# A change to a kernel

A Trainium2 kernel in Tile. Each change is traced through the code before it is run; then its result is given, and at the end why.

## The kernel

This version passes the check below.

~~~python
from contextlib import ExitStack
import concourse.bass as bass
import concourse.tile as tile
from concourse import mybir
from concourse.masks import make_identity
from concourse._compat import with_exitstack
F32 = mybir.dt.float32
I32 = mybir.dt.int32
AF = mybir.ActivationFunctionType
ALU = mybir.AluOpType
AX = mybir.AxisListType
ET = mybir.EngineType
PSUM = bass.MemoryType.PSUM
EPS = 1e-5
HEADS = 16
DH = 64
BIG = 3.0e38
@with_exitstack
def kernel_body(
    ctx: ExitStack,
    tc: tile.TileContext,
    x: bass.AP,
    lat_ctx: bass.AP,
    g_xattn: bass.AP,
    g_ffn: bass.AP,
    ln_m_g: bass.AP,
    ln_m_b: bass.AP,
    ln_l_g: bass.AP,
    ln_l_b: bass.AP,
    wq: bass.AP,
    wkv: bass.AP,
    wout: bass.AP,
    gate_w: bass.AP,
    w1: bass.AP,
    b1: bass.AP,
    w2: bass.AP,
    b2: bass.AP,
    out: bass.AP,
):
    nc = tc.nc
    P = 128
    B, S, D = x.shape
    SC = lat_ctx.shape[1]
    INNER = wq.shape[1]
    E, _, FF = w1.shape
    KD = D // P
    NF = FF // P
    NP = HEADS // 2
    CC = 3
    CP = SC // CC
    NK = SC + S
    T = B * S
    CAP = T
    PADS = E * CAP
    NSLOT = 2 * T // P + E - 1
    NE = 6
    NB = 3
    SURE = NSLOT - 3
    AHEAD = 4
    C = D + 4
    TS = T // P
    SB = P // 16
    assert S == P - P // SB and B % SB == 0
    groups = [4] * 6 + [2, 2]
    begin = [sum(groups[:g]) for g in range(len(groups))]
    group = [(g, j) for g, n in enumerate(groups) for j in range(n)]
    chunks = [(c * CP, CP) for c in range(CC)] + [(SC, S)]
    NCK = 4
    KC = (NK + NCK - 1) // NCK
    NKP = NCK * KC
    keys = [(c * KC, min(KC, NK - c * KC)) for c in range(NCK)]
    def ended(b):
        return (SB - 1) * (b // SB) + b % SB - 1 if b % SB else None
    NG = NP // 2
    outf = out.rearrange("b s d -> (b s) d")
    xf = x.rearrange("b s d -> (b s) d")
    const = ctx.enter_context(tc.tile_pool(name="const", bufs=1))
    dram = ctx.enter_context(tc.tile_pool(name="dram", bufs=1, space=bass.MemoryType.DRAM))
    xg = dram.tile([E * CAP + P, C], F32, name="xg")
    b1d = dram.tile([E, P, NF], F32, name="b1d")
    gwd = dram.tile([E, D], F32, name="gwd")
    ident = const.tile([P, P], F32, name="ident")
    make_identity(nc, ident)
    nhalf = const.tile([P, 4], F32, name="nhalf")
    nc.gpsimd.memset(nhalf, -0.5)
    rank = const.tile([P, E], F32, name="rank")
    for e in range(E):
        nc.gpsimd.memset(rank[:, e : e + 1], float(E - e))
    eoff = const.tile([P, E], F32, name="eoff")
    for e in range(E):
        nc.gpsimd.memset(eoff[:, e : e + 1], float(e * CAP))
    ones = const.tile([P, P], F32, name="ones")
    nc.gpsimd.memset(ones, 1.0)
    before = const.tile([P, P], F32, name="before")
    nc.gpsimd.memset(before, 1.0)
    nc.gpsimd.affine_select(
        out=before,
        in_=before,
        pattern=[[1, P]],
        compare_op=ALU.is_gt,
        fill=0.0,
        base=0,
        channel_multiplier=-1,
    )
    tok = const.tile([P, TS], I32, name="tok")
    nc.gpsimd.iota(tok, pattern=[[P, TS]], base=0, channel_multiplier=1)
    pad = const.tile([P, C], F32, name="pad")
    nc.gpsimd.memset(pad, 0.0)
    nc.gpsimd.iota(
        pad[:, D + 1 : D + 2].bitcast(I32), pattern=[[0, 1]], base=0, channel_multiplier=1
    )
    tokf = const.tile([P, 2], F32, name="tokf")
    nc.vector.tensor_copy(tokf, tok[:, :2])
    slot = const.tile([P, P], F32, name="slot")
    nc.gpsimd.iota(
        slot, pattern=[[1, P]], base=0, channel_multiplier=0, allow_small_or_imprecise_dtypes=True
    )
    row = const.tile([P, 1], F32, name="row")
    nc.gpsimd.iota(
        row, pattern=[[0, 1]], base=0, channel_multiplier=P, allow_small_or_imprecise_dtypes=True
    )
    sums = {
        tag: [const.tile([P, E + 4], F32, name=f"sums{tag}_{n}") for n in range(4)] for tag in "ab"
    }
    for tag in "ab":
        for n in range(4):
            nc.gpsimd.memset(sums[tag][n], 0.0)
    lg = const.tile([P, TS, E], F32, name="lg")
    macc = const.tile([P, E], F32, name="macc")
    nc.gpsimd.memset(macc, 0.0)
    tg = const.tile([P, 3], F32, name="tg")
    gw_sb = const.tile([P, E, D], F32, name="gw_sb")
    lnT = const.tile([P, 4 * KD], F32, name="lnT")
    b1T = const.tile([P, E * NF], F32, name="b1T")
    def fill(n):
        q = CAP // P
        rows = xg[n * CAP : (n + 1) * CAP, :].rearrange("(q p) c -> p q c", p=P)
        nc.sync.dma_start(rows, pad.unsqueeze(1).to_broadcast([P, q, C]))
    if True:
        at = ctx
        mp = at.enter_context(tc.tile_pool(name="map", bufs=1))
        wp = at.enter_context(tc.tile_pool(name="wattn", bufs=1))
        small = at.enter_context(tc.tile_pool(name="small", bufs=3))
        proj = at.enter_context(tc.tile_pool(name="proj", bufs=2))
        rows = at.enter_context(tc.tile_pool(name="rows", bufs=2))
        rt = at.enter_context(tc.tile_pool(name="rt", bufs=2))
        soft = at.enter_context(tc.tile_pool(name="soft", bufs=2))
        ps_m = at.enter_context(tc.tile_pool(name="ps_m", bufs=4, space=PSUM))
        ps_s = at.enter_context(tc.tile_pool(name="ps_s", bufs=2, space=PSUM))
        ends, soon = ExitStack(), ExitStack()
        kvp = ends.enter_context(tc.tile_pool(name="kvp", bufs=2))
        qk = ends.enter_context(tc.tile_pool(name="qk", bufs=2))
        wkvp = ends.enter_context(tc.tile_pool(name="wkvp", bufs=1))
        io = soon.enter_context(tc.tile_pool(name="io", bufs=3, side="right"))
        wqp = soon.enter_context(tc.tile_pool(name="wqp", bufs=1, side="right"))
        lnrows = wqp.tile([4 * KD, P], F32, name="lnrows")
        b1rows = wqp.tile([E * NF, P], F32, name="b1rows")
        wq_sb = wqp.tile([P, KD, INNER], F32, name="wq_sb")
        half = INNER // 2
        w11, w12, w22, s1, s2, s3, s4 = (
            wkvp.tile([P, 2, half], F32, name=f"wkv_{n}")
            for n in ("11", "12", "22", "s1", "s2", "s3", "s4")
        )
        wo_sb = wp.tile([P, NP, D], F32, name="wo_sb")
        xin, cin = {}, {}
        kvT, tT, qT, kT, vv = {}, {}, {}, {}, {}
        outT, lat = {}, {}
        def load(b):
            xin[b] = io.tile([S, 1, D], F32, tag="xin", name=f"xin_{b}", bufs=4)
            nc.sync.dma_start(xin[b][:, 0, :], x[b])
            cin[b] = io.tile([CP, CC, D], F32, tag="cin", name=f"cin_{b}")
            rows = lat_ctx[b].rearrange("(p c) d -> p c d", c=CC)
            for lo, hi in ((0, S), (S, CP)):
                nc.sync.dma_start(cin[b][lo:hi], rows[lo:hi])
        def stat(st, mv, c, src):
            nc.vector.bn_stats(st[:, c, :], src)
            nc.vector.bn_aggr(mv[:, c, :], st[:, c, :])
        def ln_parts(b):
            st = small.tile([CP, CC + 1, 6], F32, tag="stc", name=f"stc_{b}")
            mv = small.tile([CP, CC + 1, 2], F32, tag="mvc", name=f"mvc_{b}")
            rs = small.tile([CP, CC + 1], F32, tag="rsc", name=f"rsc_{b}")
            def latents():
                stat(st[:S], mv[:S], CC, xin[b][:, 0, :])
                gp = nc.gpsimd
                ve = small.tile([CP, CC + 1], F32, tag="vec", name=f"vec_{b}")
                gp.tensor_scalar(ve[:, :CC], mv[:, :CC, 1], EPS, None, ALU.add)
                gp.tensor_tensor(rs[:, :CC], ve[:, :CC], nhalf[:CP, :CC], ALU.pow)
                v, e = mv[:S, CC, 1:2], ve[:S, CC:]
                gp.tensor_scalar(e, v, 1.0 + EPS, EPS * EPS, ALU.mult, ALU.add)
                gp.tensor_tensor(rs[:S, CC:], e, nhalf[:S, :1], ALU.pow)
            def apply(dst, src, rows, c, r):
                nc.vector.tensor_scalar(
                    dst, src, mv[:rows, c, 0:1], rs[:rows, r : r + 1], ALU.subtract, ALU.mult
                )
            def latents_apply():
                lat[b] = io.tile([S, 1, D], F32, tag="lat", name=f"lat_{b}", bufs=2)
                apply(lat[b][:, 0, :], xin[b][:, 0, :], S, CC, CC)
            first = [lambda c=c: stat(st, mv, c, cin[b][:, c, :]) for c in range(CC)]
            then = [
                lambda c=c: apply(cin[b][:, c, :], cin[b][:, c, :], CP, c, c) for c in range(CC)
            ]
            return first + [latents], then + [latents_apply]
        def turn(b, k, eng=None):
            if b % 2 == 0 and k == 0:
                kvT[b // 2] = kvp.tile([P, KD, 2, NKP], F32, tag="kvT", name=f"kvT_{b}")
                nc.gpsimd.memset(kvT[b // 2][:, :, :, NK:], 0.0)
            ps = ps_m.tile([P, 512], F32, tag="m", name=f"ps_turn_{b}_{k}")
            for c, (o, n) in enumerate(chunks):
                src = cin[b][:, c, :] if c < CC else lat[b][:, 0, :]
                nc.tensor.transpose(
                    ps[:, o : o + n], src[:, k * P : (k + 1) * P], ident[:n, :n]
                )
            dst = kvT[b // 2][:, k, b % 2, :]
            for lo, hi, v in ((0, SC, 0), (SC, NK, 2)):
                bias = lnT[:, (v + 1) * KD + k : (v + 1) * KD + k + 1]
                scale = lnT[:, v * KD + k : v * KD + k + 1]
                if eng is None:
                    nc.scalar.activation(
                        dst[:, lo:hi], ps[:, lo:hi], AF.Identity, bias=bias, scale=scale
                    )
                else:
                    eng.tensor_scalar(dst[:, lo:hi], ps[:, lo:hi], scale, bias, ALU.mult, ALU.add)
        def q_unit(g, i):
            qT[g, i] = qk.tile([P, 2, S], F32, tag="qT", name=f"qT_{g}_{i}", bufs=6)
            ps = ps_m.tile([P, 2, S], F32, tag="m", name=f"ps_q_{g}_{i}")
            for k in range(KD):
                nc.tensor.matmul(
                    ps,
                    lhsT=wq_sb[:, k, i * P : (i + 1) * P],
                    rhs=kvT[g][:, k, :, SC:NK],
                    start=(k == 0),
                    stop=(k == KD - 1),
                )
            nc.scalar.mul(qT[g, i], ps, DH**-0.5)
        def weight_sums(kv, i):
            a, b, d, e, f, g, h = (w[:, kv, i * P : (i + 1) * P] for w in (w11, w12, w22, s1, s2, s3, s4))
            nc.gpsimd.tensor_tensor(e, g, d, ALU.add)
            nc.gpsimd.tensor_tensor(f, e, a, ALU.subtract)
            nc.gpsimd.tensor_tensor(h, b, f, ALU.subtract)
            nc.gpsimd.tensor_tensor(g, a, g, ALU.subtract)
        def input_sums(g):
            (a0, b0), (a1, b1) = ([kvT[g][:, k, u, :] for u in range(2)] for k in range(KD))
            tT[g] = kvp.tile([P, 4, NKP], F32, tag="tT", name=f"tT_{g}")
            t1, t2, t3, t4 = (tT[g][:, n, :] for n in range(4))
            return [
                lambda o=o, l=l, r=r: nc.gpsimd.tensor_tensor(o, l, r, ALU.subtract)
                for o, l, r in ((t1, b0, a0), (t2, b1, t1), (t3, b1, b0), (t4, a1, t2))
            ]
        def k_plain(b, i):
            ps = ps_m.tile([P, 512], F32, tag="m", name=f"ps_k_{b}_{i}")
            for k, w in enumerate(((w11, w12), (s3, w22))[i // NG]):
                c = (i % NG) * P
                nc.tensor.matmul(
                    ps[:, :NK],
                    lhsT=w[:, 0, c : c + P],
                    rhs=kvT[b // 2][:, k, b % 2, :NK],
                    start=(k == 0),
                    stop=(k == KD - 1),
                )
            kT[b, i] = qk.tile([P, NK], F32, tag="kT", name=f"kT_{b}_{i}", bufs=6)
            nc.scalar.copy(kT[b, i], ps[:, :NK])
        def seven(kv, j):
            g, i = divmod(j, NG)
            a, b = 2 * g, 2 * g + 1
            (a0, _), (a1, b1) = ([kvT[g][:, k, u, :] for u in range(2)] for k in range(KD))
            t1, t2, t3, t4 = (tT[g][:, n, :] for n in range(4))
            v = {}
            def new(at, n):
                if kv == 0:
                    if n is None:
                        v[at] = qk.tile([P, NK], F32, tag="tmpk", name=f"tmpk_{j}", bufs=1)
                    else:
                        v[at] = kT[n] = qk.tile(
                            [P, NK], F32, tag="kT", name=f"kT_{n[0]}_{n[1]}", bufs=6
                        )
                elif n is None:
                    v[at] = qk.tile([KC, NCK, P], F32, tag="tmpv", name=f"tmpv_{j}", bufs=1)
                else:
                    v[at] = vv[j][:, :, n[0] - a, n[1] // NG, :]
            def product(n, w, x):
                if kv == 0:
                    ps = ps_m.tile([P, 512], F32, tag="m", name=f"ps_k_{j}_{n}")[:, :NK]
                    nc.tensor.matmul(
                        ps, lhsT=w[:, 0, i * P : (i + 1) * P], rhs=x[:, :NK], start=True, stop=True
                    )
                else:
                    ps = ps_m.tile([KC, NCK, P], F32, tag="m", name=f"ps_v_{j}_{n}")
                    for c in range(NCK):
                        nc.tensor.matmul(
                            ps[:, c, :],
                            lhsT=x[:, c * KC : (c + 1) * KC],
                            rhs=w[:, 1, i * P : (i + 1) * P],
                            start=True,
                            stop=True,
                        )
                return ps
            def add(o, l, r):
                nc.gpsimd.tensor_tensor(v[o], v[l], v[r], ALU.add)
            def p1():
                if kv == 1:
                    vv[j] = proj.tile([KC, NCK, 2, 2, P], F32, tag="vv", name=f"vv_{j}")
                new("11", (a, i))
                nc.scalar.copy(v["11"], product(1, w11, a0))
            def p6():
                new("t", None)
                nc.scalar.copy(v["t"], product(6, s2, t2))
                add("t", "11", "t")
            def p7():
                new("21", (a, i + NG))
                nc.scalar.copy(v["21"], product(7, s3, t3))
                add("21", "t", "21")
            def p5():
                new("22", (b, i + NG))
                nc.scalar.copy(v["22"], product(5, s1, t1))
                new("12", (b, i))
                add("12", "t", "22")
                add("22", "21", "22")
            def last(at, n, w, x):
                nc.vector.tensor_tensor(v[at], product(n, w, x), v[at], ALU.add)
            return (
                [p1, p6, p7, p5],
                [
                    lambda: last("11", 2, w12, a1),
                    lambda: last("21", 4, w22, t4),
                    lambda: last("12", 3, s4, b1),
                ],
            )
        pss, nmx, ex, sm, exT = {}, {}, {}, {}, {}
        def heads_of(n):
            g, m = divmod(n, 2 * NG)
            return 2 * g + m % 2, (m // 2, m // 2 + NG)
        def scores(n):
            b, pairs = heads_of(n)
            for i in pairs:
                ps = ps_s.tile([S, 2, 512], F32, tag="s", name=f"ps_s_{b}_{i}")
                for j in range(2):
                    r = slice(j * DH, (j + 1) * DH)
                    nc.tensor.matmul(
                        ps[:, j, :NK],
                        lhsT=qT[b // 2, i][r, b % 2, :],
                        rhs=kT[b, i][r, :],
                        start=True,
                        stop=True,
                    )
                pss[b, i] = ps
            for i in pairs:
                nmx[b, i] = soft.tile([S, 2], F32, tag="nmx", name=f"nmx_{b}_{i}", bufs=4)
                nc.vector.tensor_reduce(
                    nmx[b, i], pss[b, i][:, :, :NK], AX.X, ALU.max, negate=True
                )
        def exps(n, p):
            b, i = heads_of(n)[0], heads_of(n)[1][p]
            ps = pss.pop((b, i))
            t = soft.tile([S, 2, NKP], F32, tag="ex", name=f"ex_{b}_{i}", bufs=4)
            nc.gpsimd.memset(t[:, :, NK:], 0.0)
            sm[b, i] = soft.tile([S, 2], F32, tag="sm", name=f"sm_{b}_{i}", bufs=4)
            for j in range(2):
                nc.scalar.activation(
                    t[:, j, :NK],
                    ps[:, j, :NK],
                    AF.Exp,
                    bias=nmx[b, i][:, j : j + 1],
                    accum_out=sm[b, i][:, j : j + 1],
                )
            ex[b, i] = t
        def norm(n, p):
            b, i = heads_of(n)[0], heads_of(n)[1][p]
            rc = soft.tile([S, 2], F32, tag="rc", name=f"rc_{b}_{i}", bufs=4)
            nc.vector.reciprocal(rc, sm.pop((b, i)))
            for j in range(2):
                nc.vector.tensor_scalar_mul(
                    ex[b, i][:, j, :NK], ex[b, i][:, j, :NK], rc[:, j : j + 1]
                )
        def turn_attn(n, h):
            b, i, j = heads_of(n)[0], heads_of(n)[1][h // 2], h % 2
            ps = ps_m.tile([KC, NCK, S], F32, tag="m", name=f"ps_t_{b}_{i}_{j}")
            for c in range(NCK):
                nc.tensor.transpose(
                    ps[:, c, :], ex[b, i][:, j, c * KC : (c + 1) * KC], ident[:S, :S]
                )
            exT[b, i, j] = soft.tile([KC, NCK, S], F32, tag="exT", name=f"exT_{b}_{i}_{j}", bufs=9)
            nc.vector.tensor_copy(exT[b, i, j], ps)
        def attend(j):
            g, i = divmod(j, NG)
            ps = ps_m.tile([P, 2, 2 * S], F32, tag="m", name=f"ps_o_{j}")
            for r in range(2):
                for x in range(2):
                    for c, (_, m) in enumerate(keys):
                        for y in range(2):
                            nc.tensor.matmul(
                                ps[y * DH : (y + 1) * DH, r, x * S : (x + 1) * S],
                                lhsT=vv[j][:m, c, x, r, y * DH : (y + 1) * DH],
                                rhs=exT[2 * g + x, i + r * NG, y][:m, c, :],
                                start=(c == 0),
                                stop=(c == NCK - 1),
                            )
            t, end = 2 * g * S, 2 * (g + 1) * S
            while t < end:
                slab, at = divmod(t, P)
                n = min(P - at, end - t)
                if slab not in outT:
                    outT[slab] = soft.tile([P, NP, P], F32, tag="outT", name=f"outT_{slab}", bufs=3)
                o = t - 2 * g * S
                nc.scalar.copy(outT[slab][:, i::NG, at : at + n], ps[:, :, o : o + n])
                t += n
        xr, sel, topv = {}, {}, {}
        ps_p, rsx, mvx, x1 = {}, {}, {}, {}
        def load_slab(i):
            x1[i] = rows.tile([P, D], F32, tag="x1", name=f"x1_{i}")
            nc.sync.dma_start(x1[i], xf[i * P : (i + 1) * P, :])
        def project(i):
            g, j = group[i]
            if j == 0:
                xr[g] = rows.tile([P, groups[g], 2, C], F32, tag="xr", name=f"xr_{g}")
                nc.gpsimd.memset(xr[g][:, :, :, D + 2 :], 0.0)
            ps_p[i] = ps_m.tile([P, D], F32, tag="m", name=f"ps_p_{i}")
            heads = outT.pop(i)
            for c in range(NP):
                nc.tensor.matmul(
                    ps_p[i],
                    lhsT=heads[:, c, :],
                    rhs=wo_sb[:, c, :],
                    start=(c == 0),
                    stop=(c == NP - 1),
                )
        def residual(i):
            nc.vector.scalar_tensor_tensor(
                x1[i], ps_p.pop(i), tg[:, 0:1], x1[i], ALU.mult, ALU.add
            )
            nc.sync.dma_start(outf[i * P : (i + 1) * P, :], x1[i])
            st = small.tile([P, 1, 6], F32, tag="stx", name=f"stx_{i}")
            mvx[i] = small.tile([P, 1, 2], F32, tag="mvx", name=f"mvx_{i}")
            stat(st, mvx[i], 0, x1[i])
            ve = small.tile([P, 1], F32, tag="vex", name=f"vex_{i}")
            nc.gpsimd.tensor_scalar(ve, mvx[i][:, 0, 1:2], EPS, None, ALU.add)
            rsx[i] = small.tile([P, 1], F32, tag="rsx", name=f"rsx_{i}")
            nc.gpsimd.tensor_tensor(rsx[i], ve, nhalf[:, :1], ALU.pow)
        def normed(i):
            g, j = group[i]
            nc.vector.tensor_scalar(
                xr[g][:, j, 0, :D], x1[i], mvx[i][:, 0, 0:1], rsx[i], ALU.subtract, ALU.mult
            )
            nc.gpsimd.tensor_copy(xr[g][:, j, 1, :D], xr[g][:, j, 0, :D])
        def logits_of(i, lo, hi):
            g, j = group[i]
            for e in range(lo, hi):
                junk = rt.tile([P, D], F32, tag="junk", name=f"junk_{i}_{e}", bufs=1)
                nc.vector.tensor_tensor_reduce(
                    junk,
                    xr[g][:, j, 0, :D],
                    gw_sb[:, e, :],
                    1.0,
                    0.0,
                    ALU.mult,
                    ALU.add,
                    lg[:, i, e : e + 1],
                )
        def over_e(v):
            return v.unsqueeze(2).to_broadcast([P, v.shape[1], E])
        def over_b(v, n):
            return v.unsqueeze(1).to_broadcast([P, n, E])
        def first_largest(src, n, g):
            mx = rt.tile([P, src.shape[1]], F32, tag=f"mx{n}", name=f"mx{n}_{g}")
            nc.vector.tensor_reduce(mx, src, AX.X, ALU.max)
            at = rt.tile([P, src.shape[1], E], F32, tag=f"sel{n}", name=f"sel{n}_{g}")
            nc.vector.tensor_tensor(at, src, over_e(mx), ALU.is_equal)
            nc.vector.tensor_tensor(at, at, over_b(rank, src.shape[1]), ALU.mult)
            top = rt.tile([P, src.shape[1]], F32, tag=f"top{n}", name=f"top{n}_{g}")
            nc.vector.tensor_reduce(top, at, AX.X, ALU.max)
            nc.vector.tensor_tensor(at, at, over_e(top), ALU.is_equal)
            return mx, at
        outgoing = []
        def route_parts(g):
            RG, b0 = groups[g], begin[g]
            logits = lg[:, b0 : b0 + RG, :]
            v = {}
            def new(tag, shape, dtype=F32):
                v[tag] = rt.tile(shape, dtype, tag=tag, name=f"{tag}_{g}")
                return v[tag]
            def first_choice():
                v["m1"], v["s1"] = first_largest(logits, 1, g)
            def second_choice():
                rest = new("rest", [P, RG, E])
                nc.vector.scalar_tensor_tensor(rest, v["s1"], -BIG, logits, ALU.mult, ALU.add)
                v["m2"], v["s2"] = first_largest(rest, 2, g)
                th = new("th", [P, RG])
                nc.vector.tensor_tensor(th, v["m1"], v["m2"], ALU.subtract)
            def counts():
                both = new("both", [P, RG, E])
                nc.vector.tensor_tensor(both, v["s1"], v["s2"], ALU.add)
                had = new("had", [P, RG, E])
                nc.vector.tensor_copy(had[:, 0, :], macc)
                for j in range(1, RG):
                    nc.vector.tensor_tensor(
                        had[:, j, :], had[:, j - 1, :], both[:, j - 1, :], ALU.add
                    )
                nc.vector.tensor_tensor(macc, had[:, RG - 1, :], both[:, RG - 1, :], ALU.add)
            def places():
                ps = ps_m.tile([P, RG, E], F32, tag="m", name=f"ps_pos_{g}")
                v["ps"] = ps
                nc.tensor.matmul(
                    ps, lhsT=before, rhs=v["both"], start=True, stop=False
                )
                nc.tensor.matmul(ps, lhsT=ones, rhs=v["had"], start=False, stop=True)
            def tanh():
                nc.scalar.activation(v["th"], v["th"], AF.Tanh, scale=0.5)
            def gates():
                half = new("half", [P, RG])
                nc.vector.tensor_scalar(half, v["th"], tg[:, 2:3], None, ALU.mult)
                nc.vector.tensor_scalar(xr[g][:, :, 0, D], half, tg[:, 2:3], None, ALU.add)
                nc.vector.tensor_scalar(
                    xr[g][:, :, 1, D], half, -1.0, tg[:, 2:3], ALU.mult, ALU.add
                )
                for k in range(2):
                    nc.gpsimd.tensor_copy(
                        xr[g][:, :, k, D + 1].bitcast(I32), tok[:, b0 : b0 + RG]
                    )
            def slots_of():
                place = new("place", [P, RG, E])
                nc.vector.tensor_tensor(place, v["ps"], over_b(eoff, RG), ALU.add)
                slot = new("slot", [P, 2, RG])
                for k, s in enumerate((v["s1"], v["s2"])):
                    nc.vector.tensor_tensor(s, s, place, ALU.mult)
                    nc.vector.tensor_reduce(slot[:, k, :], s, AX.X, ALU.add)
                sloti = new("sloti", [P, 2, RG], I32)
                nc.vector.tensor_copy(sloti, slot)
                for j in range(RG):
                    for k in range(2):
                        outgoing.append(
                            lambda j=j, k=k: nc.gpsimd.indirect_dma_start(
                                out=xg[:, :],
                                out_offset=bass.IndirectOffsetOnAxis(
                                    ap=sloti[:, k, j : j + 1], axis=0
                                ),
                                in_=xr[g][:, j, k, :],
                                in_offset=None,
                            )
                        )
            def strangers():
                far = new("far", [P, 2, E])
                nc.vector.tensor_tensor(
                    far, tokf.unsqueeze(2).to_broadcast([P, 2, E]), v["ps"][:, :2, :], ALU.subtract
                )
                nc.vector.scalar_tensor_tensor(
                    far, v["both"][:, :2, :], float(T), far, ALU.mult, ALU.add
                )
            def stranger_hits(j, e):
                v["hit"] = rt.tile([P, 2, P], F32, tag="hit", name=f"hit_{j}_{e}", bufs=1)
                nc.vector.tensor_tensor(
                    v["hit"],
                    slot.unsqueeze(1).to_broadcast([P, 2, P]),
                    v["far"][:, j, e : e + 2].unsqueeze(2).to_broadcast([P, 2, P]),
                    ALU.is_equal,
                )
            def stranger_ids(j, e):
                if j == 0 and e == 0:
                    new("one", [P, E])
                ps = ps_m.tile([P, 2], F32, tag="m", name=f"ps_ids_{j}_{e}")
                for n in range(2):
                    nc.tensor.matmul(
                        ps[:, n : n + 1],
                        lhsT=v["hit"][:, n, :],
                        rhs=tokf[:, j : j + 1],
                        start=True,
                        stop=True,
                    )
                at = v["one"][:, e : e + 2]
                if j == 0:
                    nc.vector.tensor_copy(at, ps)
                else:
                    nc.vector.tensor_tensor(at, ps, at, ALU.add)
            def strangers_out():
                idi = new("idi", [P, E], I32)
                nc.vector.tensor_copy(idi, v["one"])
                nc.sync.dma_start(
                    xg[:PADS, D + 1 : D + 2].rearrange("(e p) o -> p e o", p=CAP)[:P].bitcast(I32),
                    idi.unsqueeze(2),
                )
            pads = strangers, stranger_hits, stranger_ids, strangers_out
            if g == 0:
                return first_choice, second_choice, tanh, counts, places, gates, slots_of, pads
            return first_choice, second_choice, tanh, counts, places, gates, slots_of
        def counted():
            ps = ps_m.tile([P, E], F32, tag="m", name=f"ps_count_{nc.next_id()}")
            nc.tensor.matmul(ps, lhsT=ones, rhs=macc, start=True, stop=True)
            return ps
        def whole_blocks(tag, rows_, less, up):
            whole = mp.tile([P, E], I32, name=f"whole{tag}")
            if less is None:
                nc.vector.tensor_scalar(whole, rows_, up, None, ALU.add)
            else:
                nc.vector.scalar_tensor_tensor(whole, rows_, up, less, ALU.add, ALU.subtract)
            nc.vector.tensor_single_scalar(whole, whole, -P, op=ALU.bitwise_and)
            size = sums[tag][0]
            nc.vector.tensor_copy(size[:, 4:], whole)
            for n in range(3):
                src, dst = sums[tag][n : n + 2]
                nc.vector.tensor_tensor(
                    dst[:, 4:], src[:, 4:], src[:, 4 - (1 << n) : E + 4 - (1 << n)], ALU.add
                )
            return size[:, 4:], sums[tag][3][:, 3:]
        def located(tag, first, start, last):
            begun = mp.tile([P, E], F32, name=f"begun{tag}")
            where = mp.tile([P, 4], F32, name=f"where{tag}")
            one = mp.tile([P, 1], F32, name=f"one{tag}")
            nc.vector.tensor_scalar(begun, first[:, :E], row, None, ALU.is_le)
            nc.vector.tensor_reduce(where[:, 0:1], begun, AX.X, ALU.add)
            nc.vector.tensor_tensor(
                begun[:, : E - 1], begun[:, : E - 1], begun[:, 1:], ALU.subtract
            )
            step = mp.tile([P, E], F32, name=f"step{tag}")
            nc.vector.tensor_tensor(step, start, first[:, :E], ALU.subtract)
            nc.vector.tensor_tensor(step, step, begun, ALU.mult)
            nc.vector.tensor_reduce(one, step, AX.X, ALU.add)
            nc.vector.tensor_tensor(where[:, 1:2], one, row, ALU.add)
            yield
            nc.vector.tensor_scalar(one, row, float(-NB * P), None, ALU.add)
            nc.vector.tensor_scalar(begun, first[:, :E], one, None, ALU.is_le)
            nc.vector.tensor_reduce(one, begun, AX.X, ALU.add)
            if last is not None:
                nc.vector.tensor_tensor(one, one, last, ALU.add)
            nc.vector.tensor_tensor(where[:, 2:3], one, where[:, 0:1], ALU.not_equal)
            nc.vector.tensor_scalar(where[:, 0:1], where[:, 0:1], -1.0, None, ALU.add)
            nc.vector.memset(where[:, 3:4], 1.0)
            if last is not None:
                nc.vector.tensor_tensor(one, row, first[:, E : E + 1], ALU.is_lt)
                nc.vector.tensor_copy(where[:, 3:4], one)
                r = where[:, 1:2]
                nc.vector.tensor_scalar(r, r, float(-PADS), None, ALU.add)
                nc.vector.tensor_scalar(r, r, one, float(PADS), ALU.mult, ALU.add)
            wherei = mp.tile([P, 4], I32, name=f"wherei{tag}")
            nc.vector.tensor_copy(wherei, where)
            found["ab".index(tag)] = wherei
        found = {}
        def locate_early():
            full, first = whole_blocks("a", found.pop("ps"), None, 0.0)
            taken = mp.tile([P, E], F32, name="taken")
            nc.vector.tensor_scalar(
                taken, first[:, :E], -1.0, float(NE * P), ALU.mult, ALU.add
            )
            nc.vector.tensor_scalar(taken, taken, 0.0, None, ALU.max)
            nc.vector.tensor_tensor(taken, taken, full, ALU.min)
            found["taken"] = taken
            found["start"] = mp.tile([P, E], F32, name="start")
            nc.vector.tensor_tensor(found["start"], taken, eoff, ALU.add)
            yield
            yield from located("a", first, eoff, None)
            yield
            last = found["last"] = mp.tile([P, 1], F32, name="last")
            begun = mp.tile([P, E], F32, name="begunl")
            nc.vector.tensor_scalar(last, row, float((NE - NB) * P), None, ALU.add)
            nc.vector.tensor_scalar(begun, first[:, :E], last, None, ALU.is_le)
            nc.vector.tensor_reduce(last, begun, AX.X, ALU.add)
            nc.vector.tensor_scalar(begun[:, :1], row, float(NB * P), None, ALU.is_lt)
            nc.vector.tensor_tensor(last, last, begun[:, :1], ALU.mult)
            yield
        def locate_late():
            _, first = whole_blocks("b", found.pop("ps"), found["taken"], float(P - 1))
            for _ in located("b", first, found["start"], found["last"]):
                pass
        weights_of = []
        def weight_buffers(pool, n):
            weights_of.append(
                (
                    pool.tile([P, KD, FF], F32, name=f"w1_{n}"),
                    pool.tile([P, NF], F32, name=f"b1_{n}"),
                    pool.tile([P, NF, D], F32, name=f"w2_{n}"),
                    pool.tile([P, D], F32, name=f"b2_{n}"),
                )
            )
        xs, xsT, hid, psy, ys = {}, {}, {}, {}, {}
        def number(t, n, most, engines=(ET.SP,)):
            late, i = (0, t) if t < NE else (1, t - NE)
            return nc.values_load(
                found[late][i : i + 1, n : n + 1],
                engines=list(engines),
                min_val=0,
                max_val=most,
                skip_runtime_bounds_check_because="made above from counts that add up to 2 * T",
            )
        def fetch_rows(t):
            r = number(t, 1, PADS)
            i, new = (t - NE) % (AHEAD + 1 + NE), AHEAD + 1
            if t < NE or i >= new:
                xs[t] = found["early"].tile([P, C], F32, tag="xs", name=f"xs_{t}", bufs=NE)
            else:
                xs[t] = found["rows"].tile([P, C], F32, tag="xs", name=f"xs_{t}", bufs=new)
            nc.sync.dma_start(xs[t], xg[bass.ds(r, P), :])
        def fetch_weights(t):
            e = number(t, 0, E - 1)
            new = {"cond": number(t, 2, 1)} if t >= NB else {}
            w1t, b1t, w2t, b2t = weights_of[t % NB]
            for dst, src in (
                (w1t, w1[bass.ds(e, 1)].rearrange("o (k p) f -> p (o k) f", p=P)),
                (b1t, b1d[bass.ds(e, 1)].rearrange("o p c -> p (o c)")),
                (w2t, w2[bass.ds(e, 1)].rearrange("o (c p) d -> p (o c) d", p=P)),
                (b2t, b2[bass.ds(e, 1), :].to_broadcast([P, D])),
            ):
                nc.sync.dma_start(dst, src, **new)
        def turn_rows(t, copy=None):
            ps = ps_m.tile([P, KD, P], F32, tag="m", name=f"ps_x_{t}")
            for k in range(KD):
                nc.tensor.transpose(ps[:, k, :], xs[t][:, k * P : (k + 1) * P], ident)
            xsT[t] = found["tiles"].tile([P, KD, P], F32, tag="xsT", name=f"xsT_{t}")
            (copy or nc.vector.tensor_copy)(xsT[t], ps)
        def hidden(t, lo=0, hi=NF):
            w1t, b1t, _, _ = weights_of[t % NB]
            if lo == 0:
                hid[t] = found["tiles"].tile([P, NF, P], F32, tag="h", name=f"h_{t}")
            for f in range(lo, hi):
                ps = ps_m.tile([P, P], F32, tag="m", name=f"ps_h_{t}_{f}")
                for k in range(KD):
                    nc.tensor.matmul(
                        ps,
                        lhsT=w1t[:, k, f * P : (f + 1) * P],
                        rhs=xsT[t][:, k, :],
                        start=(k == 0),
                        stop=(k == KD - 1),
                    )
                nc.scalar.activation(hid[t][:, f, :], ps, AF.Gelu, bias=b1t[:, f : f + 1])
        def second(t):
            w2t = weights_of[t % NB][2]
            psy[t] = ps_s.tile([P, D], F32, tag="s", name=f"ps_y_{t}")
            for f in range(NF):
                nc.tensor.matmul(
                    psy[t],
                    lhsT=hid[t][:, f, :],
                    rhs=w2t[:, f, :],
                    start=(f == 0),
                    stop=(f == NF - 1),
                )
        def biased(t):
            ys[t] = found["tiles"].tile([P, D], F32, tag="y", name=f"y_{t}")
            nc.vector.tensor_tensor(ys[t], psy.pop(t), weights_of[t % NB][3], ALU.add)
        def combine(t):
            if t not in ys:
                biased(t)
            y = ys.pop(t)
            nc.vector.tensor_scalar(y, y, xs[t][:, D : D + 1], None, ALU.mult)
            nc.gpsimd.indirect_dma_start(
                out=outf,
                out_offset=bass.IndirectOffsetOnAxis(
                    ap=xs[t][:, D + 1 : D + 2].bitcast(I32), axis=0
                ),
                in_=y,
                in_offset=None,
                compute_op=ALU.add,
            )
        def others(ends):
            ends.close()
            more = ctx.enter_context(tc.tile_pool(name="wexp2", bufs=1))
            found["rows"] = ctx.enter_context(tc.tile_pool(name="rows2", bufs=1))
            found["tiles"] = ctx.enter_context(tc.tile_pool(name="tiles", bufs=2))
            for n in range(1, NB):
                weight_buffers(more, n)
            for t in range(1, NB):
                fetch_weights(t)
        order = ExitStack()
        order.enter_context(
            tc.manual_schedule(engines={ET.PE, ET.DVE, ET.Activation, ET.SP, ET.Pool})
        )
        load(0)
        for n, v in enumerate((ln_m_g, ln_m_b, ln_l_g, ln_l_b)):
            nc.scalar.dma_start(
                lnrows[n * KD : (n + 1) * KD, :], v.rearrange("(k p) -> k p", p=P)
            )
        def key_value_weights(eng, kv, lo, hi):
            for w, k, h in ((w11, 0, 0), (s3, 0, 1), (w12, 1, 0), (w22, 1, 1)):
                c = kv * INNER + h * half
                eng.dma_start(w[:, kv, lo:hi], wkv[k * P : (k + 1) * P, c + lo : c + hi])
        def query_weights(eng, lo, hi):
            for h in range(2):
                c = slice(h * half + lo, h * half + hi)
                eng.dma_start(wq_sb[:, :, c], wq[:, c].rearrange("(k p) f -> p k f", p=P))
        key_value_weights(nc.scalar, 0, 0, 2 * P)
        load(1)
        query_weights(nc.scalar, 0, 2 * P)
        key_value_weights(nc.sync, 1, 0, 2 * P)
        key_value_weights(nc.sync, 0, 2 * P, half)
        load(2)
        query_weights(nc.sync, 2 * P, half)
        key_value_weights(nc.sync, 1, 2 * P, half)
        load(3)
        nc.sync.dma_start(tg[:, 0:1], g_xattn.partition_broadcast(P))
        nc.sync.dma_start(tg[:, 1:2], g_ffn.partition_broadcast(P))
        nc.sync.dma_start(wo_sb, wout.rearrange("(c p) d -> p c d", p=P))
        nc.sync.dma_start(b1rows, b1.rearrange("e (c p) -> (e c) p", p=P))
        nc.sync.dma_start(gwd, gate_w.rearrange("d e -> e d"), allow_slow_non_contiguous=True)
        nc.sync.dma_start(gw_sb, gwd.unsqueeze(0).to_broadcast([P, E, D]))
        nc.sync.dma_start(xg[PADS : PADS + P, :], pad)
        (f0, t0), (f1, t1), (ln_now, ln_then) = (ln_parts(b) for b in range(3))
        def do(parts):
            for part in parts:
                part()
        def idle(w):
            ps = ps_m.tile([P, 4, P], F32, tag="m", name=f"ps_idle_{w}")
            nc.tensor.matmul(
                ps, lhsT=ones, rhs=ones.unsqueeze(1).to_broadcast([P, 4, P]), start=True, stop=True
            )
        idle(0)
        ps = ps_m.tile([P, 4 * KD], F32, tag="m", name="ps_ln")
        nc.tensor.transpose(ps, lnrows, ident[: 4 * KD, : 4 * KD])
        for w in range(1, 4):
            idle(w)
        do(f0)
        nc.vector.tensor_copy(lnT, ps)
        do(t0)
        turn(0, 0)
        turn(0, 1, nc.vector)
        for i in (0, NG):
            k_plain(0, i)
        do(f1)
        weight_sums(0, 1)
        do(t1)
        turn(1, 0)
        turn(1, 1, nc.vector)
        for i in (0, NG):
            q_unit(0, i)
        sums_now = input_sums(0)
        do(sums_now)
        scores(0)
        exps(0, 0)
        k_plain(1, 0)
        exps(0, 1)
        k_plain(1, NG)
        norm(0, 0)
        weight_sums(1, 0)
        ahead, behind = {}, {}
        (ahead[0, 1], behind[0, 1]) = seven(0, 1)
        do(ahead[0, 1][:1])
        q_unit(0, 1)
        norm(0, 1)
        do(ahead[0, 1][1:])
        do(ln_now)
        def b1_turned():
            ps = ps_m.tile([P, E * NF], F32, tag="m", name="ps_b1")
            nc.tensor.transpose(ps, b1rows, ident[: E * NF, : E * NF])
            nc.vector.tensor_copy(b1T, ps)
            nc.sync.dma_start(
                b1d.rearrange("e p c -> p e c"), b1T.rearrange("p (e c) -> p e c", e=E)
            )
        LAST = B * NG
        fills = {1: 3, 2: 3, 3: 2}
        sums_at = {0: (0, 2), 1: (1, 1), 2: (0, 3), 3: (1, 2), 4: (0, 0), 5: (1, 3)}
        filled, due, extra = 0, LAST, []
        for n in range(LAST):
            if n % NG == 0:
                b = n // NG
                if b + 4 < B:
                    load(b + 4)
                for _ in range(fills.get(b, 0)):
                    fill(filled)
                    filled += 1
            g, m = divmod(n, 2 * NG)
            jk, jv, odd = (n + 3) // 2, n // 2, n % 2
            for kv, j in ((0, jk), (1, jv)):
                if (kv, j) not in ahead and j < LAST // 2:
                    ahead[kv, j], behind[kv, j] = seven(kv, j)
            none = [lambda: None] * 4
            if n < LAST - 4:
                one, two = ((1, jv), (0, jk))[odd], ((0, jk), (1, jv))[odd]
                one, two = ahead.get(one, none), behind[two]
                slots = [[two[0], one[0]], [two[1]], [one[1], two[2]], [one[2]], [one[3]]]
            else:
                slots = [[], [], [], [], []]
                if n == LAST - 4:
                    for slot_, unit in zip(slots, behind[0, jk]):
                        slot_.append(unit)
                if n < LAST - 2:
                    j = LAST // 2 - 2 + odd
                    if (1, j) not in ahead:
                        ahead[1, j], behind[1, j] = seven(1, j)
                    one, two = ahead[1, j], behind[1, j]
                    for slot_, units in zip(slots, (one[:2], one[2:3], one[3:], two[:2], two[2:])):
                        slot_ += units
            qn = [n] if n < LAST - 8 else {LAST - 8: [n, n + 1], LAST - 7: [n + 1, n + 2, n + 3]}.get(n, [])
            for n_ in qn:
                qg, qi = divmod((n_ + 3) // 2, NG)
                if qg < B // 2:
                    slots[1].insert(0, lambda qg=qg, i=qi + NG * (1 - n_ % 2): q_unit(qg, i))
            pe = [[], [], [], [], []]
            dve = [[], [], [], []]
            if n in sums_at:
                dve[1].append(lambda: weight_sums(*sums_at[n]))
            nb = 2 * g + 2
            if nb < B:
                if m in (0, 2):
                    for h in range(4):
                        dve[h].append(ln_then[h])
                if m == 1:
                    pe[1] += [lambda k=k: turn(nb, k) for k in range(KD)]
                    ln_now, ln_then = ln_parts(nb + 1)
                if m == 3:
                    pe[1] += [lambda k=k: turn(nb + 1, k) for k in range(KD)]
                if m == 4:
                    for h, part in enumerate(input_sums(g + 1)):
                        dve[h].append(part)
                if m == 7 and nb + 2 < B:
                    ln_now, ln_then = ln_parts(nb + 2)
                if m == 1 or (m == 7 and nb + 2 < B):
                    for h in range(4):
                        dve[h].append(ln_now[h])
            if n == 1:
                nc.scalar.activation(tg[:, :2], tg[:, :2], AF.Tanh)
                nc.scalar.mul(tg[:, 2:3], tg[:, 1:2], 0.5)
            if n == 3:
                dve[2].append(b1_turned)
            for u in range(2):
                i = ended(2 * g - 2 + u) if g > 0 else None
                if m == 6 + u and ended(2 * g + u) is not None and g + 1 < B // 2:
                    load_slab(ended(2 * g + u))
                if i is None:
                    continue
                if m == 0:
                    pe[2 + 2 * u].append(lambda i=i: project(i))
                if m == u:
                    dve[3 - 3 * u].append(lambda i=i: residual(i))
                if m == 2 + 2 * u:
                    dve[0].append(lambda i=i: normed(i))
                    for h in range(1, 4):
                        dve[h].append(lambda h=h, i=i: logits_of(i, 2 * h - 2, 2 * h))
                if m == 3 + 2 * u:
                    dve[0].append(lambda i=i: logits_of(i, 6, 8))
                    if group[i][1] == groups[group[i][0]] - 1:
                        due, todo = n + 1, group[i][0]
            if n == due:
                r = route_parts(todo)
                dve[1].append(r[0])
                dve[2] += r[1:3]
                dve[3].append(r[3])
            if n == due + 1:
                pe[0].append(r[4])
                dve[0].append(r[5])
                if todo > 0:
                    dve[1].append(r[6])
                else:
                    far, hits, ids, ids_out = r[7]
                    dve[1].append(far)
                    at = [(j, e) for j in range(2) for e in range(0, E, 2)]
                    extra = [[lambda: None]]
                    for k in range(len(at) + 1):
                        extra.append([lambda p=p: ids(*p) for p in at[k - 1 : k] if k > 0])
                        extra[-1] += [lambda p=p: hits(*p) for p in at[k : k + 1]]
                    extra += [[ids_out], [r[6]]]
            if n == LAST - 9:
                pe[0].append(lambda: found.update(ps=counted()))
                early = locate_early()
                dve[1].append(lambda: next(early))
            if n == LAST - 8:
                for h in range(3):
                    dve[h].append(lambda: next(early))
            if n == LAST - 6:
                soon.close()
                weight_buffers(ctx.enter_context(tc.tile_pool(name="wexp", bufs=1, side="right")), 0)
                found["early"] = ctx.enter_context(tc.tile_pool(name="early", bufs=1, side="right"))
                for t in range(NE):
                    fetch_rows(t)
                fetch_weights(0)
            if n == LAST - 2:
                pe[0] += [lambda: others(ends), lambda: turn_rows(0)]
                pe[1] += [lambda: hidden(0, 0, 2)]
                pe[2] += [lambda: hidden(0, 2, 4)]
                pe[3].append(lambda: hidden(0, 4, 6))
                pe[4] += [lambda: hidden(0, 6, 8), lambda: turn_rows(1, nc.scalar.copy)]
            if n == LAST - 1:
                for h in range(4):
                    pe[h].append(lambda h=h: hidden(1, 2 * h, 2 * h + 2))
                pe[4].append(lambda: turn_rows(2, nc.scalar.copy))
            if n > 0 and n % 2 == 0:
                attend(n // 2 - 1)
            more = n + 1 < LAST
            if more:
                scores(n + 1)
                exps(n + 1, 0)
            for h in range(5):
                for unit in slots[h] + pe[h]:
                    unit()
                if h == 4:
                    break
                turn_attn(n, h)
                for part in dve[h]:
                    part()
                if outgoing:
                    outgoing.pop(0)()
                if extra:
                    do(extra.pop(0))
                if more and h == 0:
                    exps(n + 1, 1)
                if more and h in (1, 3):
                    norm(n + 1, h // 2)
        i, g = TS - 2, len(groups) - 1
        while outgoing:
            outgoing.pop(0)()
        for u in range(2):
            load_slab(i + u)
        attend(LAST // 2 - 1)
        hidden(2, 0, 1)
        for u in range(2):
            project(i + u)
        residual(i)
        second(0)
        residual(i + 1)
        normed(i)
        hidden(2, 1, 2)
        normed(i + 1)
        logits_of(i, 0, E)
        biased(0)
        logits_of(i + 1, 0, E)
        fetch_weights(3)
        first_choice, second_choice, tanh, counts, places, gates, slots_of = route_parts(g)
        turn_rows(3, nc.scalar.copy)
        hidden(2, 2, 5)
        first_choice()
        second_choice()
        tanh()
        hidden(2, 5, 8)
        counts()
        second(1)
        places()
        found["ps"] = counted()
        gates()
        slots_of()
        while outgoing:
            outgoing.pop(0)()
        locate_late()
        combine(0)
        combine(1)
        fetch_weights(4)
        for t in range(NE, NE + AHEAD):
            fetch_rows(t)
        hidden(3)
        turn_rows(4)
        second(2)
        combine(2)
        fetch_weights(5)
        def run(begin, end, follow):
            for t in range(begin, end):
                hidden(t)
                if t + 1 < end:
                    turn_rows(t + 1)
                if t > begin or follow:
                    second(t - 1)
                    combine(t - 1)
                if NE <= t < end - AHEAD:
                    fetch_rows(t + AHEAD)
                if follow and t + 2 < end:
                    fetch_weights(t + 2)
            second(end - 1)
            combine(end - 1)
        run(4, SURE, True)
        order.close()
        more = number(SURE, 3, 1, (ET.SP, ET.PE, ET.DVE, ET.Activation, ET.Pool))
        with tc.If(more):
            for t in range(SURE, NSLOT):
                fetch_rows(t)
                fetch_weights(t)
            turn_rows(SURE)
            run(SURE, NSLOT, False)
_INS = [
    "x", "ctx_1024", "g_xattn", "g_ffn",
    "L0_xattn_ln_m_g", "L0_xattn_ln_m_b", "L0_xattn_ln_l_g", "L0_xattn_ln_l_b",
    "L0_xattn_Wq", "L0_xattn_Wkv", "L0_xattn_Wout",
    "L0_ffn_gate_w", "L0_ffn_w1", "L0_ffn_b1", "L0_ffn_w2", "L0_ffn_b2",
]
_OUTS = [((32, 112, 256), "float32")]
def kernel(**inputs):
    import numpy as _np
    import concourse.bacc as _bacc
    import concourse.tile as _tile
    from concourse import mybir as _mybir
    from concourse.bass_utils import run_bass_kernel_spmd as _run
    nc = _bacc.Bacc("TRN2", target_bir_lowering=False, num_devices=1)
    arrays, args = {}, []
    for name in _INS:
        a = _np.ascontiguousarray(inputs[name])
        arrays[f"in_{name}_dram"] = a
        args.append(nc.dram_tensor(f"in_{name}_dram", a.shape, _mybir.dt.from_np(a.dtype), kind="ExternalInput").ap())
    for i, (shape, dtype) in enumerate(_OUTS):
        dt = _mybir.dt.from_np(_np.dtype(dtype))
        args.append(nc.dram_tensor(f"out_{i}_dram", shape, dt, kind="ExternalOutput").ap())
    with _tile.TileContext(nc) as tc:
        kernel_body(tc, *args)
    r = _run(nc, [arrays], core_ids=[0])
    got = tuple(r.results[0][f"out_{i}_dram"] for i in range(len(_OUTS)))
    return got[0]
~~~

## The check

Each version is built for the chip and then run in the instruction-level simulator with its race detector on. The run must end, and the outputs must be finite and agree with the reference within bounds. A version can fail by a data race, a semaphore race, a deadlock, NaN or inf, wrong values, a read of memory that it has not written, or a refusal by the build. The simulator fills memory that was never written with NaN and refuses most reads of bytes that still belong to an earlier tile. Tile gives a tile its slot at its first write; tiles of one tag take their slots in the order in which the code first writes them, while other ready work may be reordered; a deadlock over slots is found when the kernel is built. The race detector takes semaphore waits and drains, with what follows from them, as order. Queue order serves between TensorE's matmuls and transposes, except in the row-tile case below; on another engine it does not order a compute instruction's write after an earlier compute instruction's read, whatever the distance. It also counts as data races, when nothing orders them, two engines on one PSUM bank and 32-partition quadrant, reads included; two matmuls from different row tiles of one tiling mode into one bank and quadrant; and two Pool instructions in which different Q7 cores both read or both write the same 16 partitions, the cores being counted from each operand's start partition. A wait on an engine's compute instruction covers its earlier compute instructions. Most reads of SBUF or PSUM bytes last written under another tensor's name are refused, padding included.

## Change 1, to the kernel above

~~~diff
--- before.py
+++ after.py
@@ -164,7 +164,7 @@
         wo_sb = wp.tile([P, NP, D], F32, name="wo_sb")
         xin, cin = {}, {}
         kvT, tT, qT, kT, vv = {}, {}, {}, {}, {}
-        outT, lat = {}, {}
+        outT, lat, shift = {}, {}, {}
         def load(b):
             xin[b] = io.tile([S, 1, D], F32, tag="xin", name=f"xin_{b}", bufs=4)
             nc.sync.dma_start(xin[b][:, 0, :], x[b])
@@ -188,10 +188,24 @@
                 v, e = mv[:S, CC, 1:2], ve[:S, CC:]
                 gp.tensor_scalar(e, v, 1.0 + EPS, EPS * EPS, ALU.mult, ALU.add)
                 gp.tensor_tensor(rs[:S, CC:], e, nhalf[:S, :1], ALU.pow)
+                if b > 1:
+                    shift[b] = small.tile([CP, CC + 1], F32, tag="sh", name=f"sh_{b}")
+                    for r, c in ((slice(CP), slice(CC)), (slice(S), slice(CC, CC + 1))):
+                        gp.tensor_scalar(ve[r, c], mv[r, c, 0], -1.0, None, ALU.mult)
+                        gp.tensor_tensor(shift[b][r, c], ve[r, c], rs[r, c], ALU.mult)
             def apply(dst, src, rows, c, r):
-                nc.vector.tensor_scalar(
-                    dst, src, mv[:rows, c, 0:1], rs[:rows, r : r + 1], ALU.subtract, ALU.mult
-                )
+                if b > 1:
+                    nc.scalar.activation(
+                        dst,
+                        src,
+                        AF.Identity,
+                        bias=shift[b][:rows, c : c + 1],
+                        scale=rs[:rows, r : r + 1],
+                    )
+                else:
+                    nc.vector.tensor_scalar(
+                        dst, src, mv[:rows, c, 0:1], rs[:rows, r : r + 1], ALU.subtract, ALU.mult
+                    )
             def latents_apply():
                 lat[b] = io.tile([S, 1, D], F32, tag="lat", name=f"lat_{b}", bufs=2)
                 apply(lat[b][:, 0, :], xin[b][:, 0, :], S, CC, CC)
@@ -368,9 +382,7 @@
             rc = soft.tile([S, 2], F32, tag="rc", name=f"rc_{b}_{i}", bufs=4)
             nc.vector.reciprocal(rc, sm.pop((b, i)))
             for j in range(2):
-                nc.vector.tensor_scalar_mul(
-                    ex[b, i][:, j, :NK], ex[b, i][:, j, :NK], rc[:, j : j + 1]
-                )
+                nc.scalar.mul(ex[b, i][:, j, :NK], ex[b, i][:, j, :NK], rc[:, j : j + 1])
         def turn_attn(n, h):
             b, i, j = heads_of(n)[0], heads_of(n)[1][h // 2], h % 2
             ps = ps_m.tile([KC, NCK, S], F32, tag="m", name=f"ps_t_{b}_{i}_{j}")
~~~

### Trace

**Step 1, hunks in order.**
- Hunk 1 adds a Python dict `shift`.
- Hunk 2a, in `latents()`: for `b > 1` it makes tile `sh_{b}` of `[CP, CC + 1]` in pool `small` (tag `sh`, 3 slots). It adds four Pool instructions that overwrite `ve` and fill `shift[b]`.
- Hunk 2b, in `apply`: for `b > 1` a ScalarE `AF.Identity` with bias `shift` and scale `rs` replaces the VectorE subtract/multiply. It touches `cin` (in place) and `lat`.
- Hunk 3, in `norm`: two `nc.scalar.mul` with a `[S, 1]` factor replace two VectorE multiplies on `ex`.
- No PSUM tile changes. No semaphore is written by hand.

**Step 2, shapes of the Pool additions.** Trip one has `r = slice(CP)`, `c = slice(3)`: `mv[:CP, 0:3, 0]` is `[CP, 3]` with step 2, and `ve`, `rs`, `shift` are each `[CP, 3]`. Trip two has `r = slice(112)`, `c = slice(3, 4)`: every operand is `[112, 1]`. All operands are fp32 in SBUF from partition 0, so GpSimd may touch them. A multiply by an immediate has the same form as the existing `gp.tensor_scalar(e, v, 1.0 + EPS, ...)`.

**Step 3, are all those bytes written?** `mv[:CP, 0:3]` comes from `first[0..2]`, which run before `latents`. `mv[:S, 3]` comes from the `stat` at the top of `latents`. `rs[:CP, :3]` and `rs[:S, 3]` come from the two `pow` instructions just above. Rows S to CP of column 3 were never written, but trip two stops at S, and `apply` with `rows = S`, `c = 3` reads only `shift[:S, 3:4]`.

**Step 4, does reusing `ve` spoil the rsqrt?** The first `pow` reads `ve[:, :CC]` and the second reads `ve[:S, CC:]`. The new writes come afterwards in program order on Pool. Pool queue order alone would not order a write after a read for the detector, but Tile tracks WAR on tile accesses and emits the waits. `manual_schedule` receives engine queues here, and nothing printed turns dependency tracking off. Every operand starts at partition 0, so core k works on its own 16 partitions in each instruction. No pair mixes cores.

**Step 5, is `shift[b]` present when `apply` runs?**
- b = 0, 1: `f0, t0, f1, t1` take the old branch and need no key.
- b = 2: `do(ln_now)` runs before the loop and creates `shift[2]`. At n = 0 (m = 0), `ln_then[h]` for h = 0..3 uses it.
- b = 3: n = 1 makes new parts and runs `ln_now[3]`, which is `latents`, at h = 3. The applies are at n = 2.
- b = 4: parts are made at n = 7 and applied at n = 8 (g = 1, m = 0).
- Middle, g = 7: b = 17 has statistics at n = 57 and applies at n = 58.
- Last: g = 14, nb = 30. b = 31 has statistics at m = 1 and applies at m = 2. At m = 7, `nb + 2 = 32 < 32` is false. At g = 15 nothing is added.

The closure takes `b` from `ln_parts`' argument, so it does not drift with the loop.

**Step 6, do slots of `sh` cycle?** `sh_5` takes the slot of `sh_2`, whose last reader was at n = 0, whereas `sh_5` is written at n = 9. In general `sh_{b-3}`'s readers all precede `sh_b`'s first write in program order. The slot wait therefore points backwards.

**Step 7, can the longer ScalarE queue close a cycle?** The fixed order is the order of the code. Each moved instruction stays where its VectorE twin stood, so each dependency still points to earlier code. Checks on the other slots:
- `lat_2` is first written at n = 0, h = 3. Its slot belonged to `lat_0`, which `turn(0, ...)` read before the loop.
- `load(6)` at n = 8 reuses `xin_2`, last read at n = 0, and `cin_3`, last read by `turn(3, ...)` at n = 3.
- `ex` has four slots, and its first writer is still the `memset` in `exps`.
- PSUM tags `m` and `s` see the same first writes and releases. ScalarE drains `ps_q` and `ps_k` later in time, but its added work waits only for earlier Pool, VectorE or DMA results.

**Step 8, arithmetic of the new apply.** ACTIVATE computes `func(scale * in + bias)`. With scale rs and bias -mean·rs this gives (x - mean)·rs, the old value up to rounding. For latents `rs` column 3 is the doubled-norm factor, and shift column 3 uses the same one. Both `c` and `r` arguments are equal in every call (`c, c` and `CC, CC`), so bias and scale columns match. Cancellation is harmful only for a mean far above the deviation, and no printed line suggests that.

**Step 9, legality of the ScalarE forms.** The Trainium skill's ScalarE page allows `[128,1]` pointer operands for scale and bias, and `turn` already uses that Identity form. For `cin`, input and output are identical ranges, so elements map to themselves. `nc.scalar.mul` with a pointer factor is scale alone. The printed code only shows it with a float, but the engine's scale accepts per-partition operands. Identity and copy sit in every table set, so `Exp` and `Tanh` are unaffected.

**Step 10, `norm` ordering.** `exps` writes `ex[:, j, :NK]` and `sm` on ScalarE, VectorE makes `rc`, then ScalarE scales `ex` in place. That is a same-engine RAW plus a VectorE RAW, both on tracked tiles. `turn_attn` transposes afterwards and waits for ScalarE. At n the loop runs `norm(n + 1, 0)` at h = 1, after `exps(n + 1, 0)` and after `exps(n + 1, 1)` at h = 0. `norm(n + 1, 1)` at h = 3 is later still. Pad columns NK onward keep the Pool zeros.

**Step 11, space.** The addition is 3 × 32 = 96 bytes per partition. The attention-phase total, with D = 256, E = 8, NF = 8 and 32-byte rounding, is about:
- const 13344, map 576, wo 8192, small 1056, proj 16384, rows 18688, rt 4352;
- soft 28800 + 32·NKP, kvp 64·NKP, qk 7424 + 28·NK;
- wkvp 28672, io 15360, wqp 9216.

The fixed part is 152064 bytes. SC is not printed, so NK is open: CP lies between 113 and 128. At NK = 469 the sum is near 210.6 thousand bytes, against about 212,800 usable. At NK = 487 it is 212576, which also holds. Only a narrow band of NK lets the old code fit and the new one miss by 96 bytes. This remains the one unclosed risk.

**Step 12, weighing.** No race, missing write or reversed wait appeared. The riskiest new access is ScalarE's read of `shift[b]` as bias. It is closed by `gp.tensor_tensor(shift[b][r, c], ve[r, c], rs[r, c], ALU.mult)`, which runs one loop trip or more earlier under Tile's tracking. The forecast is a pass, with a small remainder for SBUF space and for the pointer form of `nc.scalar.mul`.

Verdict before the run: it passes the check (chance of passing: 90 in 100).

### Result

The version passed the check. It also gave the right result on a Trainium2 chip.

## Why change 1 passed

A near version read memory that it had not written, or went out of bounds:

~~~text
RuntimeError: Attempt to read data for sbuf tensor mvc_0_234 (id: 51) accessed memory that's partially uninitialized
~~~

From that version to this one:

~~~diff
--- before.py
+++ after.py
@@ -189,11 +189,22 @@
                 gp.tensor_scalar(e, v, 1.0 + EPS, EPS * EPS, ALU.mult, ALU.add)
                 gp.tensor_tensor(rs[:S, CC:], e, nhalf[:S, :1], ALU.pow)
-                gp.tensor_scalar(ve, mv[:, :, 0], -1.0, None, ALU.mult)
-                gp.tensor_tensor(ve, ve, rs, ALU.mult)
-                shift[b] = ve
+                if b > 1:
+                    shift[b] = small.tile([CP, CC + 1], F32, tag="sh", name=f"sh_{b}")
+                    for r, c in ((slice(CP), slice(CC)), (slice(S), slice(CC, CC + 1))):
+                        gp.tensor_scalar(ve[r, c], mv[r, c, 0], -1.0, None, ALU.mult)
+                        gp.tensor_tensor(shift[b][r, c], ve[r, c], rs[r, c], ALU.mult)
             def apply(dst, src, rows, c, r):
-                nc.scalar.activation(
-                    dst, src, AF.Identity, bias=shift[b][:rows, c : c + 1], scale=rs[:rows, r : r + 1]
-                )
+                if b > 1:
+                    nc.scalar.activation(
+                        dst,
+                        src,
+                        AF.Identity,
+                        bias=shift[b][:rows, c : c + 1],
+                        scale=rs[:rows, r : r + 1],
+                    )
+                else:
+                    nc.vector.tensor_scalar(
+                        dst, src, mv[:rows, c, 0:1], rs[:rows, r : r + 1], ALU.subtract, ALU.mult
+                    )
             def latents_apply():
                 lat[b] = io.tile([S, 1, D], F32, tag="lat", name=f"lat_{b}", bufs=2)
~~~

The place that could most easily break is column `CC` of `mv`. `stat(st[:S], mv[:S], CC, xin[b][:, 0, :])` writes it for 112 rows only, while the tile has `CP` rows. `for lo, hi in ((0, S), (S, CP))` implies that `CP` exceeds 112. The changed code splits the work: `(slice(CP), slice(CC)), (slice(S), slice(CC, CC + 1))`. The first pair reads the three context columns on all rows, and the second reads the latent column on the 112 written rows. `rs` has the same two extents, and `apply` reads `shift[b][:rows, c : c + 1]` with `rows` equal to `S` for that column.

The near version read `mv[:, :, 0]` whole. Its message names `mvc_0_234` as partially uninitialized, which fits rows 112 to `CP` of column 3 at `b = 0`. The `b > 1` guard alone would not remove that read for later `b`; the split does. The rule, that unwritten memory must as a rule not be read, comes from the check and the message.

The move to ScalarE keeps the value, since scale `rs` and bias minus mean times `rs` give (x − mean)·`rs`. The statistics stand at least one loop trip before the applies, or before the loop for `b = 2`.

The trace in hindsight. Step 3 decided it, and step 2 supplied the extents. Step 11 is false twice. "map 576" should be 512: sixteen tiles of 32 bytes (six names for each of two tags, plus `taken`, `start`, `last`, `begunl`), so the fixed part is 152000. "Only a narrow band of NK" is empty at a limit of about 212,800: NK is 3·CP + 112, so after 487 comes 490, where even the old code needs 151904 + 61120 = 213024 bytes. At 487 the new code needs 212512. SC is left out, so that step partly rested on an unseen shape. Step 7 says that the added ScalarE work waits only for Pool, VectorE or DMA results, but the write of `lat[b]` also waits for TensorE's transposes of `lat[b - 2]`, whose slot it takes; that wait points to earlier code, so the conclusion stands. The pass settles the space doubt and the pointer factor of `nc.scalar.mul` in step 9.

To carry over. When new arithmetic reads a statistics tile whose columns were filled for different row counts, compare the row extent of each column's writer with that of the new read, and do so also for the tiles derived from it.
